# Rescheduling the output-projection ("mix") tiles and their PSUM placement at the end of the adjacency loop, and reordering the gate work around the last two strips of the second graph layer

A Trainium2 kernel in raw Bass, reviewed for correctness before it was run.

## The reference

~~~python
import numpy as np
import jax
import jax.numpy as jnp
def _softmax(x, axis=-1):
    return jax.nn.softmax(x, axis=axis)
def _gelu(x):
    return jax.nn.gelu(x, approximate=True)
def _silu(x):
    return jax.nn.silu(x)
def _sigmoid(x):
    return jax.nn.sigmoid(x)
def _layernorm(x, axis=-1, eps=1e-05):
    m = jnp.mean(x, axis=axis, keepdims=True)
    v = jnp.var(x, axis=axis, keepdims=True)
    return (x - m) / jnp.sqrt(v + eps)
def _scatter_add(tgt, idx, src, axis=0):
    return tgt.at[idx].add(src)
def _segment_sum(src, seg, n):
    return jax.ops.segment_sum(src, seg, n)
kernel_name = 'mk_gps_d1_gnn_r16_ed1417'
def setup_inputs(seed: int=0):
    np.random.seed(seed)
    _w = jnp.asarray
    def _rec_inputs():
        import jax
        import jax.numpy as jnp
        _gk = jax.random.key(seed)
        x = -0.0003713 + 1 * jax.random.normal(jax.random.fold_in(_gk, 1), (3125, 256), jnp.float32)
        _s = jax.random.randint(jax.random.fold_in(_gk, 2), (25000,), 0, 3125, jnp.int32)
        _d = jax.random.randint(jax.random.fold_in(_gk, 3), (25000,), 0, 3125, jnp.int32)
        _loop = jnp.arange(3125, dtype=jnp.int32)
        src = jnp.concatenate([_s, _d, _loop])
        dst = jnp.concatenate([_d, _s, _loop])
        _o = jnp.argsort(dst, stable=True)
        src = src[_o]
        dst = dst[_o]
        edge_weight = jax.random.uniform(jax.random.fold_in(_gk, 12), (53125,), jnp.float32, 0.0, 0.999999)
        return (x, src, dst, edge_weight)
    x, src, dst, edge_weight = _rec_inputs()
    def _L0_gnn_setup():
        import jax, jax.numpy as jnp
        import numpy as np
        N = 3125
        E = 50000
        D = 256
        HD = 128
        LAYERS = 2
        HEADS = 4
        def _spmm(row, col, val, x):
            return jax.ops.segment_sum(val[:, None] * x[col], row, num_segments=N)
        key = jax.random.key(seed)
        ks = jax.random.split(key, 6)
        inputs_emb = jax.random.normal(ks[0], (N, D), dtype=jnp.float32)
        edge_row = jax.random.randint(ks[1], (E,), 0, N, dtype=jnp.int32)
        edge_col = jax.random.randint(ks[2], (E,), 0, N, dtype=jnp.int32)
        edge_val = jax.random.uniform(ks[3], (E,), dtype=jnp.float32)
        W0 = jax.random.normal(ks[4], (HD, D), dtype=jnp.float32) * (1.0 / np.sqrt(D))
        b0 = jnp.zeros((HD,), dtype=jnp.float32)
        W1 = jax.random.normal(ks[5], (HD, HD), dtype=jnp.float32) * (1.0 / np.sqrt(HD))
        b1 = jnp.zeros((HD,), dtype=jnp.float32)
        return {'inputs_emb': inputs_emb, 'W0': W0, 'b0': b0, 'W1': W1, 'b1': b1, 'edge_val': edge_val, 'edge_row': edge_row, 'edge_col': edge_col}
    _L0_gnn_all = _L0_gnn_setup()
    _L0_gnn_in = {k: v for k, v in _L0_gnn_all.items() if k in ('W0', 'b0', 'W1', 'b1')}
    del _L0_gnn_all
    def _L0_mix_setup():
        import jax, jax.numpy as jnp
        import numpy as np
        import math
        EMBED = 256
        HEADS = 4
        HEAD_DIM = EMBED // HEADS
        OUT_DIM = 256
        LN_EPS = 1e-05
        def _qkv_init(key):
            spread = math.sqrt(3.0 / EMBED)
            gain, delta = (0.01, 0.01)
            w = jax.random.uniform(key, (EMBED, EMBED), minval=-spread, maxval=spread) * gain
            return w + delta * jnp.eye(EMBED, dtype=w.dtype)
        def _layer_norm(x, g, b):
            mu = jnp.mean(x, axis=-1, keepdims=True)
            var = jnp.mean(jnp.square(x - mu), axis=-1, keepdims=True)
            return (x - mu) * jax.lax.rsqrt(var + LN_EPS) * g + b
        def _split_heads(x, B, S):
            return x.reshape(B, S, HEADS, HEAD_DIM).transpose(0, 2, 1, 3)
        key = jax.random.key(seed)
        ks = jax.random.split(key, 6)
        seq = jax.random.normal(ks[0], (4, 512, EMBED), dtype=jnp.float32)
        wq = _qkv_init(ks[1])
        wk = _qkv_init(ks[2])
        wv = _qkv_init(ks[3])
        bound = 1.0 / math.sqrt(EMBED)
        wo = jax.random.uniform(ks[4], (OUT_DIM, EMBED), minval=-bound, maxval=bound)
        bo = jax.random.uniform(ks[5], (OUT_DIM,), minval=-bound, maxval=bound)
        ln_k_g = jnp.ones((HEAD_DIM,), jnp.float32)
        ln_k_b = jnp.zeros((HEAD_DIM,), jnp.float32)
        ln_v_g = jnp.ones((HEAD_DIM,), jnp.float32)
        ln_v_b = jnp.zeros((HEAD_DIM,), jnp.float32)
        return {'seq': seq, 'wq': wq, 'wk': wk, 'wv': wv, 'wo': wo, 'bo': bo, 'ln_k_g': ln_k_g, 'ln_k_b': ln_k_b, 'ln_v_g': ln_v_g, 'ln_v_b': ln_v_b}
    _L0_mix_all = _L0_mix_setup()
    _L0_mix_in = {k: v for k, v in _L0_mix_all.items() if k in ('wq', 'wk', 'wv', 'wo', 'bo', 'ln_k_g', 'ln_k_b', 'ln_v_g', 'ln_v_b')}
    del _L0_mix_all
    def _L0_ffn_setup():
        import math
        import jax, jax.numpy as jnp
        import numpy as np
        CAPACITY_FACTOR = 1.25
        key = jax.random.key(seed)
        ks = jax.random.split(key, 5)
        B, L, D, F, E = (8, 512, 256, 1024, 8)
        h = jax.random.normal(ks[0], (B, L, D), dtype=jnp.float32)
        gate_w = jax.random.normal(ks[1], (D, E), dtype=jnp.float32) * 0.02
        gate_b = jnp.zeros((E,), dtype=jnp.float32)
        w1 = jax.random.normal(ks[2], (E, D, F), dtype=jnp.float32) * (1.0 / math.sqrt(D))
        b1 = jnp.zeros((E, F), dtype=jnp.float32)
        w2 = jax.random.normal(ks[3], (E, F, D), dtype=jnp.float32) * (1.0 / math.sqrt(F))
        b2 = jnp.zeros((E, D), dtype=jnp.float32)
        return {'h': h, 'gate_w': gate_w, 'gate_b': gate_b, 'w1': w1, 'b1': b1, 'w2': w2, 'b2': b2}
    _L0_ffn_all = _L0_ffn_setup()
    _L0_ffn_in = {k: v for k, v in _L0_ffn_all.items() if k in ('gate_w', 'gate_b', 'w1', 'b1', 'w2', 'b2')}
    del _L0_ffn_all
    return {'x': x, 'src': src, 'dst': dst, 'edge_weight': edge_weight, 'L0_gnn_W0': _L0_gnn_in['W0'], 'L0_gnn_b0': _L0_gnn_in['b0'], 'L0_gnn_W1': _L0_gnn_in['W1'], 'L0_gnn_b1': _L0_gnn_in['b1'], 'L0_mix_wq': _L0_mix_in['wq'], 'L0_mix_wk': _L0_mix_in['wk'], 'L0_mix_wv': _L0_mix_in['wv'], 'L0_mix_wo': _L0_mix_in['wo'], 'L0_mix_bo': _L0_mix_in['bo'], 'L0_mix_ln_k_g': _L0_mix_in['ln_k_g'], 'L0_mix_ln_k_b': _L0_mix_in['ln_k_b'], 'L0_mix_ln_v_g': _L0_mix_in['ln_v_g'], 'L0_mix_ln_v_b': _L0_mix_in['ln_v_b'], 'L0_ffn_gate_w': _L0_ffn_in['gate_w'], 'L0_ffn_gate_b': _L0_ffn_in['gate_b'], 'L0_ffn_w1': _L0_ffn_in['w1'], 'L0_ffn_b1': _L0_ffn_in['b1'], 'L0_ffn_w2': _L0_ffn_in['w2'], 'L0_ffn_b2': _L0_ffn_in['b2']}
def reference(x, src, dst, edge_weight, L0_gnn_W0, L0_gnn_b0, L0_gnn_W1, L0_gnn_b1, L0_mix_wq, L0_mix_wk, L0_mix_wv, L0_mix_wo, L0_mix_bo, L0_mix_ln_k_g, L0_mix_ln_k_b, L0_mix_ln_v_g, L0_mix_ln_v_b, L0_ffn_gate_w, L0_ffn_gate_b, L0_ffn_w1, L0_ffn_b1, L0_ffn_w2, L0_ffn_b2):
    import jax
    import jax.numpy as jnp
    def _L0_gnn_ref(inputs_emb, W0, b0, W1, b1, edge_val, edge_row, edge_col):
        import jax, jax.numpy as jnp
        import numpy as np
        N = 3125
        E = 50000
        D = 256
        HD = 128
        LAYERS = 2
        HEADS = 4
        def _spmm(row, col, val, x):
            return jax.ops.segment_sum(val[:, None] * x[col], row, num_segments=N)
        weights = [(W0, b0), (W1, b1)]
        h = _spmm(edge_row, edge_col, edge_val, inputs_emb)
        head_outs = []
        for _ in range(HEADS):
            outputs = h
            layer_outs = []
            for l, (W, b) in enumerate(weights):
                z = _spmm(edge_row, edge_col, edge_val, outputs)
                AxW = jax.nn.softmax(z @ W.T + b, axis=1)
                outputs = AxW if l == 0 else jnp.concatenate([AxW, AxW], axis=1)
                layer_outs.append(AxW)
            head_outs.append(jnp.concatenate(layer_outs, axis=1) + h)
        final = jnp.mean(jnp.stack(head_outs), axis=0)
        return jnp.tanh(final)
    def _L0_mix_ref(seq, wq, wk, wv, wo, bo, ln_k_g, ln_k_b, ln_v_g, ln_v_b):
        import jax, jax.numpy as jnp
        import numpy as np
        import math
        EMBED = 256
        HEADS = 4
        HEAD_DIM = EMBED // HEADS
        OUT_DIM = 256
        LN_EPS = 1e-05
        def _qkv_init(key):
            spread = math.sqrt(3.0 / EMBED)
            gain, delta = (0.01, 0.01)
            w = jax.random.uniform(key, (EMBED, EMBED), minval=-spread, maxval=spread) * gain
            return w + delta * jnp.eye(EMBED, dtype=w.dtype)
        def _layer_norm(x, g, b):
            mu = jnp.mean(x, axis=-1, keepdims=True)
            var = jnp.mean(jnp.square(x - mu), axis=-1, keepdims=True)
            return (x - mu) * jax.lax.rsqrt(var + LN_EPS) * g + b
        def _split_heads(x, B, S):
            return x.reshape(B, S, HEADS, HEAD_DIM).transpose(0, 2, 1, 3)
        B, S, _ = seq.shape
        q = _split_heads(seq @ wq.T, B, S)
        k = _split_heads(seq @ wk.T, B, S)
        v = _split_heads(seq @ wv.T, B, S)
        k = _layer_norm(k, ln_k_g, ln_k_b)
        v = _layer_norm(v, ln_v_g, ln_v_b)
        kv = jnp.einsum('bhsd,bhse->bhde', k, v) / S
        ga = jnp.einsum('bhsd,bhde->bhse', q, kv)
        ga = ga.transpose(0, 2, 1, 3).reshape(B, S, EMBED)
        return ga @ wo.T + bo
    def _L0_ffn_ref(h, gate_w, gate_b, w1, b1, w2, b2):
        import math
        import jax, jax.numpy as jnp
        import numpy as np
        CAPACITY_FACTOR = 1.25
        B, L, D = h.shape
        E = gate_w.shape[1]
        T = B * L
        C = max(1, math.ceil(CAPACITY_FACTOR * T / E))
        x = h.reshape(T, D)
        logits = x @ gate_w + gate_b
        probs = jax.nn.softmax(logits, axis=-1)
        idx = jnp.argmax(probs, axis=-1)
        prb = jnp.take_along_axis(probs, idx[:, None], axis=1)[:, 0]
        one_hot = jax.nn.one_hot(idx, E, dtype=jnp.float32)
        pos = (jnp.cumsum(one_hot, axis=0) * one_hot).sum(-1).astype(jnp.int32) - 1
        kept = pos < C
        pos_safe = jnp.where(kept, pos, C)
        buf = jnp.zeros((E, C, D), dtype=h.dtype).at[idx, pos_safe].set(x, mode='drop')
        hmid = jax.nn.relu(jnp.einsum('ecd,edf->ecf', buf, w1) + b1[:, None, :])
        ybuf = jnp.einsum('ecf,efd->ecd', hmid, w2) + b2[:, None, :]
        pos_g = jnp.minimum(pos, C - 1)
        y_tok = ybuf[idx, pos_g] * (prb * kept)[:, None]
        y = y_tok.reshape(B, L, D)
        y = jnp.nan_to_num(y, nan=0.0, posinf=10000.0, neginf=-10000.0)
        return y
    xn = _layernorm(x, axis=-1)
    x = x + _L0_gnn_ref(xn, L0_gnn_W0, L0_gnn_b0, L0_gnn_W1, L0_gnn_b1, edge_weight, src, dst) + _L0_mix_ref(xn[None], L0_mix_wq, L0_mix_wk, L0_mix_wv, L0_mix_wo, L0_mix_bo, L0_mix_ln_k_g, L0_mix_ln_k_b, L0_mix_ln_v_g, L0_mix_ln_v_b)[0]
    x = x + _L0_ffn_ref(_layernorm(x, axis=-1)[None], L0_ffn_gate_w, L0_ffn_gate_b, L0_ffn_w1, L0_ffn_b1, L0_ffn_w2, L0_ffn_b2)[0]
    return x
_drawn_inputs = setup_inputs
def setup_inputs(seed=0):
    import zlib
    import numpy as np
    out = dict(_drawn_inputs(seed))
    spreads = {'L0_gnn_b0': (0.0, 2.0),
     'L0_gnn_b1': (0.0, 2.0),
     'L0_mix_ln_k_g': (1.0, 0.6),
     'L0_mix_ln_k_b': (0.0, 0.8),
     'L0_mix_ln_v_g': (1.0, 0.6),
     'L0_mix_ln_v_b': (0.0, 0.8),
     'L0_ffn_gate_b': (0.0, 0.1),
     'L0_ffn_b1': (0.0, 0.8),
     'L0_ffn_b2': (0.0, 0.606)}
    factors = {'L0_gnn_W0': 15.929,
     'L0_gnn_W1': 64.0,
     'L0_mix_wq': 8.0,
     'L0_mix_wk': 8.0,
     'L0_mix_wv': 7.797,
     'L0_mix_wo': 7.79,
     'L0_mix_bo': 3.949}
    for name, (base, spread) in spreads.items():
        noise = np.random.default_rng([zlib.crc32(name.encode()), seed]).standard_normal(out[name].shape)
        drawn = base * np.exp(spread * noise) if base else spread * noise
        out[name] = jnp.asarray(drawn.astype(out[name].dtype))
    for name, factor in factors.items():
        out[name] = (out[name] * factor).astype(out[name].dtype)
    return out
~~~

## The kernel before

This version passed the check below.

Parts that the change does not touch are left out, as marked.

~~~python
from contextlib import ExitStack, contextmanager
import concourse.bass as bass
from concourse import mybir
from concourse.alu_op_type import AluOpType as ALU
F32 = mybir.dt.float32
BF16 = mybir.dt.bfloat16
F16 = mybir.dt.float16
I32 = mybir.dt.int32
ACT = mybir.ActivationFunctionType
AX_X = mybir.AxisListType.X
ds = bass.ds
N = 3125
E = 53125
D = 256
H = 128
P = 128
NT = 25
NE = 8
CAPX = 489
XS = 512
RES = 256 + 2
ROW = 256 + RES
NOWHERE = 1 << 20
F = 1024
NH = 8
HD = 64
FMAX = 3.4028234663852886e38
LAST = N - (NT - 1) * P
NP = NT * P
NR = NT + 1
EXTRA = NT
NG = NT * NR
EP = 125
ET = E // EP
WC = 18
C2 = WC // 2
WIN = P * WC
SW = NR * WC
GROUPS = ((0, 2), (2, 6), (6, 16), (16, 25))
KT = 5
OWN = 1024.0
MAGIC = float(1.5 * 2 ** 23)
CHUNK = 391
EPS = 1e-5
NWL = 11
XG = ((0, 7), (7, 13), (13, 19), (19, 25))
LG = ((0, 7), (7, 25))
STRIPS = [list(range(4 * k, 4 * k + 4)) for k in range(5)] + [[20, 21, 22], [23, 24]]
NS = len(STRIPS)
UNITS = [[(j, s) for s in STRIPS[k]] for k in range(NS - 1) for j in range(NT)]
UNITS += [[(j, s) for j in range(i, min(i + 2, NT)) for s in STRIPS[-1]] for i in range(0, NT, 2)]
NU = len(UNITS)
ENDW = P + LAST
ENDN = 14
NC = 32
LEAD = NT
ROOT_SEED = float(0x5F3759DF)
Z1 = STRIPS[:NS - 2] + [[20, 21], [22], [23, 24]]
NZ = len(Z1)
GATES = Z1[:NZ - 2] + [[22, 23, 24]]
NGT = len(GATES)
DOTS, DOT_TILES = 4, 2
WARM = 11
SPLIT = 25
Z_ENDS = [[min(5 * k + 5, NC) for k in range(NS)], [NC + 5 * k + 5 for k in range(NZ - 3)] + [NC + SPLIT + 1, NC + SPLIT + 6, NC + SPLIT + 8]]
def gate_of(k):
    return min(k, NGT - 1)
def freed(g):
    return g + 1 if g < NC + SPLIT else g + 2
def strip_of(u):
    return min(u // NT, NS - 1)
def width(tiles):
    return sum(P if t < NT - 1 else LAST for t in tiles)
def strip_with(t):
    return min(t // 4, NS - 2) if t < STRIPS[-1][0] else NS - 1
def chunk_of(u):
    return u // 5 if u < NT * (NS - 1) else NC - 2 + (u - NT * (NS - 1)) // (ENDN // 2)
def first_unit(n):
    return 5 * n if n < NC - 2 else NT * (NS - 1) + (n - NC + 2) * (ENDN // 2)
def last_unit(n):
    return first_unit(n + 1) - 1 if n < NC - 1 else NU - 1
def place_of(u):
    return u % 5 * 512 if u < NT * (NS - 1) else (u - first_unit(chunk_of(u))) * 2 * ENDW
def chunk_width(n):
    return 5 * 512 if n < NC - 2 else ENDW * (ENDN if n == NC - 2 else NT - ENDN)
def strip_end(k):
    return NT * (k + 1) - 1 if k < NS - 1 else NU - 1
KV_LAG = 5
HOT_IT, BUILD_IT, APPLY_IT = 2, 3, 4
HN_AT = {}
for _t in range(NT - 2):
    _k, _i = _t // 4, _t % 4
    HN_AT[NT * _k + 30 + (5 * _i if _k < 5 else _i)] = _t
MIX_AT = {40 + 4 * _m: _m for _m in range(NT - 3)}
KV_AT, T1_AT, M_AT, FOUND_AT = 33, 37, 39, 60
def ge(eng, semaphore, value):
    if not isinstance(value, int) or value > 0:
        eng.wait_ge(semaphore, value)
def graph_program(nc, a, out):
    ctx = ExitStack()
    with ctx:
        def sb(name, shape, dt=F32):
            return ctx.enter_context(nc.sbuf_tensor(name, shape, dt))
        def sem(name):
            return ctx.enter_context(nc.semaphore(name))
        def dram(name, shape, dt=F32):
            return nc.dram_tensor(name, shape, dt, kind="Internal").ap()
        adj_dram = dram("adj_dram", [NC, P, 5 * 512])
        xbuf_dram = dram("xbuf_dram", [NE * XS, D])
        rbuf_dram = dram("rbuf_dram", [NE * XS, RES])
        XX = sb("XX", [P, NT, ROW])
        XN, X1 = XX[:, :, 0:D], XX[:, :, D:2 * D]
        kp, ids = XX[:, :, 2 * D], XX[:, :, 2 * D + 1].bitcast(I32)
        XT = sb("XT", [P, 2, NP])
        HB = sb("HB", [P, NT, D])
        RY = sb("RY", [P, 6450])
        RING = sb("RING", [P, 5, 2560])
        W = sb("W", [P, 4096])
        hb = HB[:, :, :].rearrange("p t d -> p (t d)")
        xtf = XT[:, :, :].rearrange("p c n -> p (c n)")
        ring = RING[:, :, :].rearrange("p s n -> p (s n)")
        src_w = hb[:, 0:450].bitcast(I32)
# ... lines 123 to 138 left out
        Y = RY[:, 3250:6450].rearrange("p (t n) -> p t n", n=H)
        ohk = [RY[:, 3250 + 1152 * i:4402 + 1152 * i].bitcast(BF16) for i in range(2)]
        V = W[:, 0:2340].bitcast(BF16).rearrange("p (b n) -> p b n", b=2)
# ... lines 142 to 167 left out
        KC = [ring[:, 5120 + 512 * i:5632 + 512 * i] for i in range(5)] + [RY[:, 5554:6066]]
# ... lines 169 to 223 left out
        M = W[:, 3364:3876].rearrange("p (c n) -> p c n", c=2)
# ... lines 225 to 229 left out
        OHS = gate[:, 100:204].bitcast(BF16).rearrange("p (t e) -> p t e", e=NE)
# ... lines 231 to 240 left out
        ones_b = sb("ones_b", [P, P], BF16)
        sidx = sb("sidx", [P, NT], I32)
        zpad = sb("zpad", [P, 1])
        bst = sb("bst", [P, NT, 6])
        lnm = sb("lnm", [P, NT])
        lnr = sb("lnr", [P, NT])
        lna = sb("lna", [P, NT])
        lnb = sb("lnb", [P, NT])
        ps = ctx.enter_context(nc.psum_tensor("ps", [P, 8, 512], F32))
        BUILD = (0, 1)
        ACC = 3
        KVACC = 2
        RANK = 5
        MISC = 6
        PROD = 7
        HNB = 5
        MIXB = 6
        TURN = (2, 7)
        mix_bank = lambda m: MIXB if m < NT - 2 else ACC + m - (NT - 2)
        XTB = 3
        LGB = 5
        CNB = 6
        s_dst = sem("s_dst")
        s_x = [sem(f"s_xg{g}") for g in range(len(XG))]
        s_kvw = sem("s_kvw")
        s_blk = sem("s_blk")
        s_cen = sem("s_cen")
        s_fill = sem("s_fill")
        s_cast = sem("s_cast")
        s_prepared = sem("s_prepared")
        s_constb = sem("s_constb")
        s_zero = sem("s_zero")
        s_blank = sem("s_blank")
        s_const = sem("s_const")
        s_constv = sem("s_constv")
        s_cnt0 = sem("s_cnt0")
        s_tot0 = sem("s_tot0")
# ... lines 278 to 393 left out
        def _(sp):
# ... lines 395 to 403 left out
            for g, (t0, t1) in enumerate(GROUPS):
# ... lines 405 to 421 left out
                for x in {0: (1, 2, 3)}.get(g, ()):
                    t0, last = XG[x][0], min(XG[x][1], NT - 1)
                    sp.dma_start(X1[:, t0:last, :], a["x"][t0 * P:last * P, :].rearrange("(j p) d -> p j d", p=P)).then_inc(s_x[x], 16)
                    if XG[x][1] == NT:
                        sp.wait_ge(s_zero, 1)
                        sp.dma_start(X1[0:LAST, last, :], a["x"][last * P:N, :]).then_inc(s_x[x], 16)
            sp.wait_ge(s_zero, 3)
            for i in range(8):
# ... lines 430 to 483 left out
            def before(t0, t1):
                last = min(t1, NT - 1)
                sp.dma_start(out[t0 * P:last * P, :].rearrange("(t p) d -> p t d", p=P), X1[:, t0:last, :]).then_inc(s_pre, 16)
                if t1 == NT:
                    sp.dma_start(out[last * P:N, :], X1[0:LAST, last, :]).then_inc(s_pre, 16)
            for l in (0, 1):
                for q in range(NC):
# ... lines 491 to 531 left out
        def _(gp):
            gp.iota(ints[:, 0:NT], pattern=[[P, NT]], base=0, channel_multiplier=0).then_inc(s_const, 1)
            gp.memset(ones_f[:, :], 1.0).then_inc(s_const, 1)
            gp.memset(X1[:, NT - 1, :], 0.0).then_inc(s_zero, 1)
            gp.iota(ids, pattern=[[P, NT]], base=0, channel_multiplier=1).then_inc(s_zero, 1)
            gp.iota(ints[:, 32:32 + P], pattern=[[1, P]], base=0, channel_multiplier=0).then_inc(s_const, 1)
# ... lines 538 to 577 left out
            for j in range(NT):
                gp.wait_ge(s_xn, j + 1)
                gp.wait_ge(s_bmm, 37 + 4 * j)
                gp.tensor_tensor(X1[:, j, :], X1[:, j, :], bo_b[:, :], ALU.add).then_inc(s_bo, 1)
            gp.wait_ge(s_rounds, 1)
            with more_rounds(gp):
# ... lines 584 to 615 left out
        def _(act):
            half = lambda name: a[name].rearrange("(r p) n -> p r n", p=P)
            act.wait_ge(s_const, 2)
            nc.scalar.activation(rsum[:, 0, 0:1], ones_f[:, 0:1], ACT.Sqrt)
            act.dma_start(X1[:, 0:XG[0][1], :], a["x"][0:XG[0][1] * P, :].rearrange("(j p) d -> p j d", p=P)).then_inc(s_x[0], 16)
            act.dma_start(wk_n, half("L0_mix_wk")).then_inc(s_kvw, 16)
            act.dma_start(wv_n, half("L0_mix_wv")).then_inc(s_kvw, 16)
# ... lines 623 to 627 left out
            def others_out():
                act.wait_ge(s_wt, 2)
                for to, bank in ((woT, ps[:, 3, :].rearrange("p (r n) -> p r n", r=2)), (W0T[:, :, :], ps[:, 4, 0:2 * P].rearrange("p (r n) -> p r n", r=2)),
                                 (W1T[:, :], ps[:, 4, 2 * P:3 * P]), (b1T[:, :, :], ps[:, 4, 3 * P:3 * P + 64].rearrange("p (f e) -> p f e", e=NE))):
                    nc.scalar.copy(to, bank).then_inc(s_wtc, 1)
            def roots(g):
                t = slice(*LG[g])
                act.wait_ge(s_var, g + 1)
                nc.scalar.activation(lnr[:, t], lnb[:, t], ACT.Sqrt).then_inc(s_root, 1)
            def normal(j):
                act.wait_ge(s_rstd, 1 if j < LG[0][1] else 2)
                nc.scalar.activation(XN[:, j, :], X1[:, j, :], ACT.Identity, bias=lnb[:, j:j + 1], scale=lnr[:, j:j + 1]).then_inc(s_xn, 1)
            def cast(g):
                t0, t1 = GROUPS[g]
# ... lines 642 to 647 left out
            def turned(j):
                act.wait_ge(s_turned, j + 1)
                nc.scalar.copy(XT[:, :, j * P:(j + 1) * P], ps[:, MISC, D:2 * D].rearrange("p (c n) -> p c n", c=2)).then_inc(s_xt, 1)
            def squares(m):
                g, i = m // KT, m % KT
# ... lines 653 to 674 left out
            def evac(u):
# ... lines 676 to 680 left out
                act.wait_ge(s_bmm, u + 1)
                nc.scalar.copy(RING[:, n % 2, at:at + w], ps[:, u % 2, 0:w]).then_inc(s_bev, 1)
                if u == last_unit(n):
                    act.wait_ge(s_bev, u + 1)
                    w = chunk_width(n)
                    act.dma_start(adj_dram[n, :, 0:w], RING[:, n % 2, 0:w]).then_inc(s_ast[n % 2], 16)
            def strip_out(k):
                w = width(STRIPS[k])
                act.wait_ge(s_app, strip_end(k) + 1)
                ge(act, s_hnt, 4 * (k - 1))
                nc.scalar.copy(hTs[k % 2][:, 0, 0:w], ps[:, ACC, 0:w]).then_inc(s_hevA, 1)
            roots(0)
            act.wait_ge(s_wt, 1)
# ... lines 694 to 725 left out
            strip_out(NS - 1)
            def zout(l, k):
                w = width((STRIPS, Z1)[l][k])
                act.wait_ge(s_zc, Z_ENDS[l][k])
# ... lines 730 to 745 left out
            def xtout(k):
# ... lines 747 to 752 left out
                for b in range(i0 // 2, (i0 + n + 1) // 2):
                    i, w = max(i0, 2 * b), min(i0 + n, 2 * b + 2)
                    last = nc.scalar.copy(xtb[g % 2][:, i:w, :], ps[:, XTB + b, (i - 2 * b) * D:(w - 2 * b) * D].rearrange("p (t n) -> p t n", n=D))
                last.then_inc(s_xtb, 1)
# ... lines 757 to 761 left out
            for k in range(NS):
                zout(0, k)
                ex(0, k)
                tanh(0, k)
            zout(1, 0)
            for k in range(1, NZ - 2):
                if k >= 2:
                    exp8(k - 2)
                ex(1, k - 1)
                tanh(1, k - 1)
                xtout(k - 1)
                zout(1, k)
            ka, kb, kc = NZ - 3, NZ - 2, NZ - 1
            ex(1, ka)
            tanh(1, ka)
            exp8(ka - 1)
            xtout(ka)
            zout(1, kb)
            ex(1, kb)
            tanh(1, kb)
            exp8(ka)
            xtout(kb)
            zout(1, kc)
            ex(1, kc)
            tanh(1, kc)
            xtout(kc)
            act.wait_ge(s_nb, 1)
            for j in GATES[NGT - 1]:
                last = nc.scalar.activation(XN[:, j, :], X1[:, j, :], ACT.Identity, bias=nr[:, 3, j:j + 1], scale=nr[:, 1, j:j + 1])
            last.then_inc(s_xn2, 1)
            exp8(NGT - 1)
            def hidden(e):
                for f in range(8):
                    act.wait_ge(s_hid, 8 * e + f + 1)
                    if f == 0:
                        ge(act, s_y, 4 * e)
                    nc.scalar.activation(hmT[:, f, 0:CAPX], ps[:, 2 + f % 3, 0:CAPX], ACT.Relu, bias=b1T[:, f, e:e + 1]).then_inc(s_hidv, 1)
            act.wait_ge(s_disp, 16 * NT)
            for q in (2, 3):
                act.dma_start(xbs[32 * q:32 * q + 32, 0, :, :], xbuf_dram[0:XS, :].rearrange("(b j) (q f) -> q j b f", j=32, q=4)[q]).then_inc(s_tok[0], 16)
            for e in range(NE):
                hidden(e)
        @block.vector
        def _(dve):
# ... lines 806 to 840 left out
            link(v.tensor_scalar(base_f, ps[0:1, 0, 0:NT], 25.0, -25.0, ALU.mult, ALU.add))
            v.tensor_scalar(base_i[:, :], base_f, 0.0, float(E - WIN), ALU.max, ALU.min).then_inc(s_base, 1)
            dve.wait_ge(s_const, 9)
            dve.wait_ge(s_blk, 3)
# ... lines 845 to 891 left out
            def slot(j):
                b = j % 2
                rk = rank[:, j * WC:(j + 1) * WC]
                dve.wait_ge(s_rank, j + 1)
                v.tensor_reduce(rk, ps[:, RANK, 0:SW].rearrange("p (s c) -> p c s", c=WC), AX_X, ALU.max).then_inc(s_ranked, 1)
                dve.wait_ge(s_ranked, j + 1)
                ge(dve, s_slotted, j - 1)
# ... lines 899 to 924 left out
            def hots(u):
# ... lines 926 to 936 left out
                if u < LEAD:
                    v.tensor_tensor(h[:, :, 0:n, :], iota_n[:, :].unsqueeze(1).unsqueeze(1).to_broadcast([P, 2, n, P]),
                                    recs[:, 0:2, j * NR + s:j * NR + s + n].unsqueeze(3).to_broadcast([P, 2, n, P]), ALU.is_equal).then_inc(s_hot, 1)
                    return
                if u < NT * (NS - 1):
                    grid = lambda f: recs[:, f, j * NR + s:j * NR + s + n].unsqueeze(2).to_broadcast([P, n, P])
                    every = iota_n[:, :].unsqueeze(1).to_broadcast([P, n, P])
                    block = lambda a: h[:, a, 0:n, :]
                else:
                    grid = lambda f: recs[:, f, :].rearrange("p (t g) -> p t g", g=NR)[:, j:j + n // 2, s:s + 2].unsqueeze(3).to_broadcast([P, n // 2, 2, P])
                    every = iota_n[:, :].unsqueeze(1).unsqueeze(1).to_broadcast([P, n // 2, 2, P])
                    block = lambda a: h[:, a, 0:n, :].rearrange("p (t g) n -> p t g n", g=2)
                v.tensor_tensor(block(0), every, grid(0), ALU.is_equal).then_inc(s_eq, 1)
                v.tensor_tensor(block(1), every, grid(1), ALU.is_equal)
                dve.wait_ge(s_eq, u + 1 - LEAD)
                v.tensor_tensor(block(0), block(0), grid(2), ALU.mult).then_inc(s_hot, 1)
            def strip_out(k):
                w = width(STRIPS[k])
                dve.wait_ge(s_app, strip_end(k) + 1)
                ge(dve, s_hnt, 4 * (k - 1))
                v.tensor_copy(hTs[k % 2][:, 1, 0:w], ps[:, ACC + 1, 0:w]).then_inc(s_hevD, 1)
            def hn_out(t):
                dve.wait_ge(s_hnt, t + 1)
                v.tensor_copy(HB[:, t, :], ps[:, HNB, 0:D])
                v.tensor_copy(Y[:, t, :], ps[:, HNB, D:D + H]).then_inc(s_hrd, 1)
            def mixed(m):
                dve.wait_ge(s_mixp, m + 1)
                dve.wait_ge(s_bo, m + 1)
                v.tensor_tensor(X1[:, m, :], X1[:, m, :], ps[:, mix_bank(m), 0:D], ALU.add).then_inc(s_mrd, 1)
            heads = lambda x: x.rearrange("p (h d) -> p h d", d=HD)
            g_v = gvb[:, 0, :].unsqueeze(1).to_broadcast([P, 2, HD])
            b_v = gvb[:, 1, :].unsqueeze(1).to_broadcast([P, 2, HD])
            kv_t, kv_u = heads(sq[:, 0:P]), heads(sq[:, P:2 * P])
            def kv_scaled(c):
                dve.wait_ge(s_kvt, NT)
                dve.wait_ge(s_vtot, 1)
                k2 = heads(kvp[:, c, :])
                link(v.tensor_tensor(k2, heads(ps[:, KVACC, c * (P + 1):c * (P + 1) + P]), g_v, ALU.mult))
                link(v.tensor_copy(kvc[:, c:c + 1], ps[:, KVACC, c * (P + 1) + P:(c + 1) * (P + 1)]))
                link(v.tensor_scalar(kv_t, b_v, kvc[:, c:c + 1], None, ALU.mult))
                link(v.tensor_tensor(k2, k2, kv_t, ALU.add))
                link(v.tensor_scalar(k2, k2, cols[:, 1:2], None, ALU.mult))
            def kv_summed(c):
                k2 = heads(kvp[:, c, :])
                link(v.tensor_tensor(kv_t, heads(ps[:, PROD, c * P:(c + 1) * P]), g_v, ALU.mult))
                link(v.tensor_scalar(kv_u, b_v, float(N), None, ALU.mult))
                link(v.tensor_tensor(kv_t, kv_t, kv_u, ALU.add))
# ... lines 984 to 988 left out
            def stats(x):
                dve.wait_ge(s_x[x], 16 if XG[x][1] < NT else 32)
                for j in range(*XG[x]):
                    v.bn_stats(bst[:, j, :], X1[:, j, :]).then_inc(s_stats, 1)
            def variances(g):
                dve.wait_ge(s_stats, LG[g][1])
# ... lines 995 to 1007 left out
            for it in range(NU + 8):
# ... lines 1009 to 1035 left out
                if it == FOUND_AT + 4:
                    dve.wait_ge(s_found, 2)
                    for c in range(2):
                        v.scalar_tensor_tensor(out=gate_w[:, c, :], in0=ps[:, PROD, NE:2 * NE], scalar=-1.0 / D, in1=gate_w[:, c, :], op0=ALU.mult, op1=ALU.add).then_inc(s_gwc, 1)
                    link(v.tensor_scalar(prow[:, :], ps[0:1, PROD, 0:1], float(E), 1.0, ALU.is_lt, ALU.add))
                    v.tensor_copy(rounds[:, :], prow[:, :]).then_inc(s_rounds, 1)
                if it in (KV_AT, KV_AT + 2):
                    kv_scaled((it - KV_AT) // 2)
                if it in (KV_AT + 1, KV_AT + 3):
                    kv_summed((it - KV_AT) // 2)
                if it == T1_AT + 1:
                    dve.wait_ge(s_t1, 1)
                    v.tensor_copy(t1s, ps[:, MIXB, :].rearrange("p (c n) -> p c n", c=2)).then_inc(s_t1v, 1)
                if it == M_AT + 1:
                    dve.wait_ge(s_m, 1)
                    v.tensor_copy(M[:, :, :], ps[:, PROD, :].rearrange("p (c n) -> p c n", c=2)).then_inc(s_mv, 1)
                if it - 3 in HN_AT:
                    hn_out(HN_AT[it - 3])
                if it - 3 in MIX_AT:
                    mixed(MIX_AT[it - 3])
            strip_out(NS - 1)
            mixed(NT - 3)
            hn_out(NT - 2)
            mixed(NT - 2)
            hn_out(NT - 1)
            mixed(NT - 1)
            with more_rounds(dve):
                dve.wait_ge(s_app, NU)
                for i in range(2):
                    dve.wait_ge(s_ast[i], 16 * NC // 2)
                dve.wait_ge(s_mixp, NT)
                dve.wait_ge(s_hevA, NS)
                dve.wait_ge(m_iota, 1)
                v.tensor_copy(e_iota, e_int)
                v.memset(e_tile, 0.0)
                dve.wait_ge(m_load, 48)
                v.tensor_copy(e_srcf, e_src)
                v.tensor_copy(e_dstf, e_dst).then_inc(m_prep, 1)
                dve.wait_ge(m_prep, 1)
                dve.sem_inc(m_add, 1)
                with dve.Fori(0, NT) as j:
                    with dve.Fori(0, ET) as c:
                        dve.wait_ge(m_mm, j * ET + c + 1)
                        v.tensor_scalar(e_dot, iota_n[0:EP, :], e_dstf[:, ds(c, 1)], e_val[:, ds(c, 1)], ALU.is_equal, ALU.mult)
# ... lines 1080 to 1087 left out
                dve.sem_inc(m_hrd, 1)
                def strip(k, w, chunks):
                    dve.wait_ge(m_app, chunks)
                    v.tensor_copy(hTs[0][:, :, 0:w * P], ps[:, ACC:ACC + 2, 0:w * P]).then_inc(m_hev, 1)
                    for i in range(w):
                        t = k * 4 + i
# ... lines 1094 to 1096 left out
                with dve.Fori(0, NS - 1) as k:
                    strip(k, 4, k * 5 + 6)
                strip(NS - 1, 1, 33)
                dve.wait_ge(m_hrd, NT + 1)
            for k in range(NS):
                b, n = k % 2, len(STRIPS[k])
                t = slice(STRIPS[k][0], STRIPS[k][0] + n)
                dve.wait_ge(s_zt[0], k + 1)
                v.tensor_reduce(nmx[:, b, 0:n], ps[:, TURN[b], 0:n * P].rearrange("p (t n) -> p t n", n=P), AX_X, ALU.max, negate=True).then_inc(s_nm[0], 1)
                dve.wait_ge(s_ex[0], k + 1)
                link(v.reciprocal(rrec[:, b, 0:n], rsum[:, b, 0:n]))
# ... lines 1108 to 1114 left out
            def biased(k):
                b, n = k % 2, len(Z1[k])
                dve.wait_ge(s_zt[1], k + 1)
                link(v.tensor_tensor(ebuf[b][:, 0:n, :], ps[:, TURN[b], 0:n * P].rearrange("p (t n) -> p t n", n=P),
                                     gb1_b[:, :].unsqueeze(1).to_broadcast([P, n, P]), ALU.add))
                v.tensor_reduce(nmx[:, b, 0:n], ebuf[b][:, 0:n, :], AX_X, ALU.max, negate=True).then_inc(s_nm[1], 1)
            def summed(k):
                b, n = k % 2, len(Z1[k])
# ... lines 1123 to 1128 left out
            def finished(k):
                b, n, t = k % 2, len(Z1[k]), span(k)
                dve.wait_ge(s_tanh[1], k + 1)
                v.tensor_tensor(X1[:, t, H:D], X1[:, t, H:D], tbuf[b][:, 0:n, :], ALU.add).then_inc(s_x1, 1)
            def moments(k):
                dve.wait_ge(s_x1, k + 1)
# ... lines 1135 to 1184 left out
            def slotted(k):
# ... lines 1186 to 1192 left out
                link(v.tensor_tensor(td, td, OH8[:, t, :], ALU.mult))
                v.tensor_reduce(sidx[:, t], td, AX_X, ALU.max).then_inc(s_slot, 1)
            def prob(k):
                t = block_of(k)
# ... lines 1197 to 1279 left out
        def _(pe):
# ... lines 1281 to 1359 left out
            def apply(u):
                k = strip_of(u)
                w = width(STRIPS[k])
                at = RING[:, chunk_of(u) % 2, place_of(u):]
                pe.wait_ge(s_bev, u + 1)
                if UNITS[u][0][0] == 0:
                    ge(pe, s_hevA, k)
                    ge(pe, s_hevD, k)
                for i, j in enumerate(sorted({j for j, _ in UNITS[u]})):
                    for dd in range(2):
                        last = nc.tensor.matmul(ps[:, ACC + dd, 0:w], XN[:, j, dd * H:(dd + 1) * H], at[:, i * w:(i + 1) * w], start=(j == 0), stop=True, skip_group_check=True)
                last.then_inc(s_app, 1)
            def hidden_node(t):
                k = strip_with(t)
                pe.wait_ge(s_hevA, k + 1)
                pe.wait_ge(s_hevD, k + 1)
                ge(pe, s_hrd, t)
                nodes(hTs[k % 2], t - STRIPS[k][0])
                last_of_nodes[0].then_inc(s_hnt, 1)
            last_of_nodes = [None]
            def nodes(ht, i):
                c0, c1 = (ht[:, c, i * P:(i + 1) * P] for c in range(2))
                flip(ps[:, HNB, 0:P], c0)
                flip(ps[:, HNB, P:2 * P], c1)
                nc.tensor.matmul(ps[:, HNB, D:D + H], c0, W0T[:, 0, :], start=True, stop=False, skip_group_check=True)
                last_of_nodes[0] = nc.tensor.matmul(ps[:, HNB, D:D + H], c1, W0T[:, 1, :], start=False, stop=True, skip_group_check=True)
            def mix(m):
                pe.wait_ge(s_mv, 1)
                if m < NT - 2:
                    ge(pe, s_mrd, m)
                for c in range(2):
                    last = nc.tensor.matmul(ps[:, mix_bank(m), 0:D], XT[:, c, m * P:(m + 1) * P], M[:, c, :], start=(c == 0), stop=(c == 1))
                last.then_inc(s_mixp, 1)
            turn(0)
            pe.wait_ge(s_wtc, 2)
            for it in range(NU + 4):
                if it < NT:
                    product(it)
                if it < NT:
                    ranks(it)
                if it == 2:
                    others()
                if it == APPLY_IT:
                    pe.wait_ge(s_wtc, 6)
                if 1 <= it <= NT:
                    slots(it - 1)
                if it == FOUND_AT + 1:
                    pe.wait_ge(s_found, 1)
                    pe.wait_ge(s_mv, 1)
                    for c in range(2):
                        nc.tensor.matmul(ps[:, PROD, NE:2 * NE], ones_f[:, :], gate_w[:, c, :], start=(c == 0), stop=(c == 1))
                    nc.tensor.matmul(ps[0:1, PROD, 0:1], found[:, :], ones_f[:, 0:1], start=True, stop=True).then_inc(s_found, 1)
                if 0 <= it - BUILD_IT < NU:
                    build(it - BUILD_IT)
# ... lines 1414 to 1417 left out
                if it == NT + KV_LAG:
                    pe.wait_ge(s_vsum, NT)
                    pe.wait_ge(s_sq, NT)
                    nc.tensor.matmul(ps[:, PROD, 0:D], ones_f[:, :], vacc, start=True, stop=True).then_inc(s_vtot, 1)
                if it == T1_AT:
                    pe.wait_ge(s_kvp, 4)
                    for c in range(2):
                        last = nc.tensor.matmul(ps[:, MIXB, c * D:(c + 1) * D], kvp[:, c, :], wq_n[:, c, :], start=True, stop=True)
                    last.then_inc(s_t1, 1)
                if it == M_AT:
                    pe.wait_ge(s_t1v, 1)
                    for i in range(2):
                        for c in range(2):
                            last = nc.tensor.matmul(ps[:, PROD, i * D:(i + 1) * D], t1s[:, c, i * P:(i + 1) * P], woT[:, c, :], start=(c == 0), stop=(c == 1))
                    last.then_inc(s_m, 1)
                if 0 <= it - APPLY_IT < NU:
                    apply(it - APPLY_IT)
                if it in HN_AT:
                    hidden_node(HN_AT[it])
                if it in MIX_AT:
                    mix(MIX_AT[it])
            mix(NT - 3)
            hidden_node(NT - 2)
            mix(NT - 2)
            hidden_node(NT - 1)
            mix(NT - 1)
            with more_rounds(pe):
                pe.wait_ge(s_hrd, NT)
                pe.wait_ge(s_mrd, NT)
                pe.sem_inc(m_mm, 1)
                pe.sem_inc(m_app, 1)
                def edges(start):
                    for q in range(8):
                        last = nc.tensor.matmul(ps[:, q, 0:CHUNK], e_dot, e_row[:, q * CHUNK:(q + 1) * CHUNK], start=start, stop=True, skip_group_check=True)
                    last.then_inc(m_mm, 1)
                with pe.Fori(0, NT) as j:
                    pe.wait_ge(m_add, j + 1)
                    pe.wait_ge(m_pair, j * ET + 1)
                    edges(True)
                    with pe.Fori(1, ET) as c:
                        pe.wait_ge(m_pair, j * ET + c + 1)
                        edges(False)
                pe.wait_ge(m_add, NT + 1)
                def rows(w, tiles, loaded, across=512, first=0):
                    pe.wait_ge(m_chunk, loaded)
                    for i, j in enumerate(tiles):
                        for dd in range(2):
                            last = nc.tensor.matmul(ps[:, ACC + dd, 0:w], XN[:, j, dd * H:(dd + 1) * H], e_chunk[:, i * across + first:i * across + first + w],
                                                    start=(j == 0), stop=True, skip_group_check=True)
                    last.then_inc(m_app, 1)
# ... lines 1468 to 1482 left out
                pe.wait_ge(m_hrd, NT + 1)
            def strip(l, k, inserts):
                tiles = (STRIPS, Z1)[l][k]
                w = width(tiles)
                o = ps[:, k % 2, 0:w]
                first, across, per = tiles[0] % 4 * P, 4 * P, 5
                if tiles == STRIPS[-1]:
                    first, across, per = 0, ENDW, ENDN
                shared, again = l == 1 and k == NZ - 3, l == 1 and k == NZ - 2
                if k >= 2:
                    pe.wait_ge(s_zev[l], k - 1)
# ... lines 1494 to 1497 left out
                for j in range(NT):
                    i = j % per
                    g = l * NC + 5 * strip_with(tiles[0]) + j // per
                    if i == 0 and not again:
                        pe.wait_ge(s_ald[g % 5], 16 * (g // 5 + 1))
                    if k == 0:
                        if l == 0:
                            pe.wait_ge(s_hrd, j + 1)
                        else:
                            pe.wait_ge(s_sm[0], strip_with(j) + 1)
                    last = nc.tensor.matmul(o, (Y if l == 0 else S0)[:, j, :], RING[:, slot_of[g % 5], i * across + first:i * across + first + w],
                                            start=(j == 0), stop=(j == NT - 1), skip_group_check=True)
                    if j == NT - 1 or i == per - 1 and not shared:
                        last.then_inc(s_zc, 1)
                    for f in inserts.get(j, ()):
                        f()
            def turns(l, k):
                b = k % 2
                pe.wait_ge(s_zev[l], k + 1)
                if k >= 2:
                    pe.wait_ge(s_ex[0] if l == 0 else s_nm[1], k - 1)
                elif l == 1:
                    pe.wait_ge(s_ex[0], NS - 1 + k % 2)
                for i in range(len((STRIPS, Z1)[l][k])):
                    o, z = ps[:, TURN[b], i * P:(i + 1) * P], zts[b][:, i * P:(i + 1) * P]
                    last = flip(o, z) if l == 0 else nc.tensor.matmul(o, z, W1T[:, :], start=True, stop=True)
                last.then_inc(s_zt[l], 1)
            def gate_turn(k):
                pe.wait_ge(s_x1, k + 1)
                ge(pe, s_xtb, k)
                for j in Z1[k][DOT_TILES if k < DOTS else 0:]:
                    i = j - GATES[gate_of(k)][0]
                    for c in range(2):
                        last = flip(ps[:, XTB + i // 2, i % 2 * D + c * P:i % 2 * D + (c + 1) * P], X1[:, j, c * P:(c + 1) * P])
                last.then_inc(s_gturn, 1)
            def logits(k):
                g = gate_of(k)
                pe.wait_ge(s_xtb, k + 1)
# ... lines 1536 to 1541 left out
                last.then_inc(s_lg, 1)
            def counts(k):
                n, t0 = len(GATES[k]), GATES[k][0]
                pe.wait_ge(s_one8, k + 1)
                ge(pe, s_cntr, k)
                o = ps[:, CNB, 0:n * NE]
                onehot = lambda m: OH8[:, t0:t0 + m, :].rearrange("p t e -> p (t e)")
                nc.tensor.matmul(o, upto_b[:, :], onehot(n), start=True, stop=False, skip_group_check=True)
                if n > 3:
# ... lines 1551 to 1555 left out
                nc.tensor.matmul(o, ones_b[:, :], base_b[:, :].unsqueeze(1).to_broadcast([P, n, NE]), start=False, stop=False, skip_group_check=True)
                nc.tensor.matmul(o, ones_b[:, :], sums, start=False, stop=True, skip_group_check=True).then_inc(s_cnt, 1)
            def later(f, *args):
                return lambda: f(*args)
            for k in range(NS):
                strip(0, k, {7: [later(turns, 0, k - 1)]} if k else {})
            turns(0, NS - 1)
            ka, kb, kc = NZ - 3, NZ - 2, NZ - 1
            for k in range(ka):
                inserts = {}
                if k >= 2:
                    inserts[2] = [later(logits, k - 2)]
                    inserts[15] = [later(counts, k - 2)]
                if k >= 1:
                    inserts[5] = [later(turns, 1, k - 1)]
                    inserts[23] = [later(gate_turn, k - 1)]
                strip(1, k, inserts)
            strip(1, ka, {1: [later(logits, ka - 2)], 3: [later(turns, 1, ka - 1)], 15: [later(counts, ka - 2)], 21: [later(gate_turn, ka - 1)]})
            strip(1, kb, {3: [later(turns, 1, ka)], 4: [later(logits, ka - 1)], 14: [later(counts, ka - 1)], 22: [later(gate_turn, ka)]})
            strip(1, kc, {4: [later(turns, 1, kb)], 5: [later(logits, ka)], 21: [later(counts, ka), later(gate_turn, kb)]})
            turns(1, kc)
            logits(kb)
            gate_turn(kc)
            logits(kc)
            counts(NGT - 1)
            def up(e, s):
                pe.wait_ge(s_wl[s], 80 * (e // 2 + 1))
                for f in range(8):
                    ge(pe, s_hidv, 8 * e + f - 2)
                    for c in range(2):
                        if f == 0:
                            pe.wait_ge(s_xbv, 2 * e + c + 1)
                        last = nc.tensor.matmul(ps[:, 2 + f % 3, 0:CAPX], w1s[s][:, c, f * P:(f + 1) * P], xbT[:, s, c, 0:CAPX],
                                                start=(c == 0), stop=(c == 1))
                    last.then_inc(s_hid, 1)
            def down(e, s):
                for c in range(4):
                    n = min(P, CAPX - c * P)
                    ge(pe, s_yv, 4 * e + c - 1)
                    o = ps[0:n, 5 + c % 2, 0:D]
# ... lines 1596 to 1606 left out
_INS = ["x", "src", "dst", "edge_weight", "L0_gnn_W0", "L0_gnn_b0", "L0_gnn_W1", "L0_gnn_b1", "L0_mix_wq", "L0_mix_wk", "L0_mix_wv",
        "L0_mix_wo", "L0_mix_bo", "L0_mix_ln_k_g", "L0_mix_ln_k_b", "L0_mix_ln_v_g", "L0_mix_ln_v_b", "L0_ffn_gate_w", "L0_ffn_gate_b",
        "L0_ffn_w1", "L0_ffn_b1", "L0_ffn_w2", "L0_ffn_b2"]
def kernel(**inputs):
# ... lines 1611 to 1615 left out
    for name in _INS:
        v = np.ascontiguousarray(inputs[name])
        arrays[f"in_{name}"] = v
        aps[name] = nc.dram_tensor(f"in_{name}", v.shape, mybir.dt.from_np(v.dtype), kind="ExternalInput").ap()
    out = nc.dram_tensor("out_0", (N, D), F32, kind="ExternalOutput").ap()
# ... lines 1621 to 1624 left out
~~~

## The change

The change takes six of the 25 mix products out of the busy build/apply loop, so that nine now run as a burst at its end, when most PSUM banks are idle. Each held product gets its own 256-column half of a bank, so TensorE need not wait for VectorE between them. A wait on `s_mrd` in the first two `turns` protects the two banks that `turns` uses again. In the second layer, `counts`, `gate_turn` and the last `zout` move so that the final strip is evacuated and turned sooner.

~~~diff
--- before.py
+++ after.py
@@ -90,9 +90,10 @@
 HN_AT = {}
 for _t in range(NT - 2):
     _k, _i = _t // 4, _t % 4
     HN_AT[NT * _k + 30 + (5 * _i if _k < 5 else _i)] = _t
-MIX_AT = {40 + 4 * _m: _m for _m in range(NT - 3)}
+HELD = 16
+MIX_AT = {40 + 4 * _m: _m for _m in range(HELD)}
 KV_AT, T1_AT, M_AT, FOUND_AT = 33, 37, 39, 60
 def ge(eng, semaphore, value):
     if not isinstance(value, int) or value > 0:
         eng.wait_ge(semaphore, value)
@@ -255,9 +256,12 @@
         PROD = 7
         HNB = 5
         MIXB = 6
         TURN = (2, 7)
-        mix_bank = lambda m: MIXB if m < NT - 2 else ACC + m - (NT - 2)
+        HELD_AT = ((MIXB, 0), (MIXB, D), (KVACC, 0), (KVACC, D), (PROD, 0), (PROD, D), (ACC, 0), (ACC, D), (ACC + 1, 0))
+        def mix_out(m):
+            bank, at = HELD_AT[max(m - HELD, 0)]
+            return ps[:, bank, at:at + D]
         XTB = 3
         LGB = 5
         CNB = 6
         s_dst = sem("s_dst")
@@ -778,11 +782,11 @@
             xtout(ka)
             zout(1, kb)
             ex(1, kb)
             tanh(1, kb)
+            zout(1, kc)
             exp8(ka)
             xtout(kb)
-            zout(1, kc)
             ex(1, kc)
             tanh(1, kc)
             xtout(kc)
             act.wait_ge(s_nb, 1)
@@ -961,9 +965,9 @@
                 v.tensor_copy(Y[:, t, :], ps[:, HNB, D:D + H]).then_inc(s_hrd, 1)
             def mixed(m):
                 dve.wait_ge(s_mixp, m + 1)
                 dve.wait_ge(s_bo, m + 1)
-                v.tensor_tensor(X1[:, m, :], X1[:, m, :], ps[:, mix_bank(m), 0:D], ALU.add).then_inc(s_mrd, 1)
+                v.tensor_tensor(X1[:, m, :], X1[:, m, :], mix_out(m), ALU.add).then_inc(s_mrd, 1)
             heads = lambda x: x.rearrange("p (h d) -> p h d", d=HD)
             g_v = gvb[:, 0, :].unsqueeze(1).to_broadcast([P, 2, HD])
             b_v = gvb[:, 1, :].unsqueeze(1).to_broadcast([P, 2, HD])
             kv_t, kv_u = heads(sq[:, 0:P]), heads(sq[:, P:2 * P])
@@ -1053,13 +1057,14 @@
                     hn_out(HN_AT[it - 3])
                 if it - 3 in MIX_AT:
                     mixed(MIX_AT[it - 3])
             strip_out(NS - 1)
-            mixed(NT - 3)
+            mixed(HELD)
             hn_out(NT - 2)
-            mixed(NT - 2)
+            mixed(HELD + 1)
             hn_out(NT - 1)
-            mixed(NT - 1)
+            for m in range(HELD + 2, NT):
+                mixed(m)
             with more_rounds(dve):
                 dve.wait_ge(s_app, NU)
                 for i in range(2):
                     dve.wait_ge(s_ast[i], 16 * NC // 2)
@@ -1384,12 +1389,11 @@
                 nc.tensor.matmul(ps[:, HNB, D:D + H], c0, W0T[:, 0, :], start=True, stop=False, skip_group_check=True)
                 last_of_nodes[0] = nc.tensor.matmul(ps[:, HNB, D:D + H], c1, W0T[:, 1, :], start=False, stop=True, skip_group_check=True)
             def mix(m):
                 pe.wait_ge(s_mv, 1)
-                if m < NT - 2:
-                    ge(pe, s_mrd, m)
+                ge(pe, s_mrd, min(m, HELD))
                 for c in range(2):
-                    last = nc.tensor.matmul(ps[:, mix_bank(m), 0:D], XT[:, c, m * P:(m + 1) * P], M[:, c, :], start=(c == 0), stop=(c == 1))
+                    last = nc.tensor.matmul(mix_out(m), XT[:, c, m * P:(m + 1) * P], M[:, c, :], start=(c == 0), stop=(c == 1))
                 last.then_inc(s_mixp, 1)
             turn(0)
             pe.wait_ge(s_wtc, 2)
             for it in range(NU + 4):
@@ -1435,13 +1439,14 @@
                 if it in HN_AT:
                     hidden_node(HN_AT[it])
                 if it in MIX_AT:
                     mix(MIX_AT[it])
-            mix(NT - 3)
+            mix(HELD)
             hidden_node(NT - 2)
-            mix(NT - 2)
+            mix(HELD + 1)
             hidden_node(NT - 1)
-            mix(NT - 1)
+            for m in range(HELD + 2, NT):
+                mix(m)
             with more_rounds(pe):
                 pe.wait_ge(s_hrd, NT)
                 pe.wait_ge(s_mrd, NT)
                 pe.sem_inc(m_mm, 1)
@@ -1513,8 +1518,10 @@
                         f()
             def turns(l, k):
                 b = k % 2
                 pe.wait_ge(s_zev[l], k + 1)
+                if l == 0 and k < 2:
+                    pe.wait_ge(s_mrd, NT)
                 if k >= 2:
                     pe.wait_ge(s_ex[0] if l == 0 else s_nm[1], k - 1)
                 elif l == 1:
                     pe.wait_ge(s_ex[0], NS - 1 + k % 2)
@@ -1570,11 +1577,13 @@
                     inserts[5] = [later(turns, 1, k - 1)]
                     inserts[23] = [later(gate_turn, k - 1)]
                 strip(1, k, inserts)
             strip(1, ka, {1: [later(logits, ka - 2)], 3: [later(turns, 1, ka - 1)], 15: [later(counts, ka - 2)], 21: [later(gate_turn, ka - 1)]})
-            strip(1, kb, {3: [later(turns, 1, ka)], 4: [later(logits, ka - 1)], 14: [later(counts, ka - 1)], 22: [later(gate_turn, ka)]})
-            strip(1, kc, {4: [later(turns, 1, kb)], 5: [later(logits, ka)], 21: [later(counts, ka), later(gate_turn, kb)]})
+            strip(1, kb, {3: [later(turns, 1, ka)], 4: [later(logits, ka - 1)]})
+            strip(1, kc, {4: [later(counts, ka - 1)], 6: [later(gate_turn, ka)], 13: [later(turns, 1, kb), later(logits, ka)]})
             turns(1, kc)
+            counts(ka)
+            gate_turn(kb)
             logits(kb)
             gate_turn(kc)
             logits(kc)
             counts(NGT - 1)
~~~

## The check

The check is the build for the chip, then a run in the instruction-level simulator with its race detector on. The run must end, and the outputs must be finite and agree with the reference within bounds. The ways it can end:

A. it passes
B. a data race: two accesses to the same memory (SBUF, PSUM or DRAM) that nothing orders, a PSUM bank conflict among them
C. a semaphore race: a wait that different increments can meet, or an increment or clear that is not ordered with a wait and can change what the wait sees
D. deadlock or hang: instructions wait on each other for ever, whether the build finds the cycle, the simulator stops, or the run times out
E. NaN or inf turns up in an output or on the way
F. wrong values: finite, but they differ from the reference by more than the check allows
G. a read of memory that was never written or still holds another tile's data, or an access out of bounds
H. the build refuses the kernel: no space, an operand or instruction that the hardware rules do not allow, or a check of the builder such as low-precision accumulation
I. the chip stops the program with an error

## The review, before the run

**Held mix tiles in PSUM (highest risk).** `HELD_AT` has nine entries for m = 16..24, and `max(m - HELD, 0)` gives 0..8, so indices are in range. No two held tiles share bytes, but four pairs share a bank:
- 16 and 17 in bank 6
- 18 and 19 in bank 2
- 20 and 21 in bank 7
- 22 and 23 in bank 3

TensorE writes through `mix`; VectorE reads through `mixed`. The only back-pressure is `ge(pe, s_mrd, min(m, HELD))`, which stays at 16 for every held tile. It covers `mixed(0..15)` and nothing later.

**Pair 18/19.** After `hidden_node(NT - 1)`, TensorE runs `mix(18)`..`mix(24)` with no further effective wait. VectorE runs `mixed(17)`, `hn_out(24)`, `mixed(18)`.
- `mixed(18)` starts once `s_mixp` reaches 19, when `mix(18)` completes.
- TensorE then goes straight into `mix(19)`, into columns 256..511 of the same bank 2 on all partitions.
- No semaphore orders the `mixed(18)` read against the `mix(19)` write.

They should also overlap in time. The operands are fp32 with 256 columns and two contraction steps, so a mix takes at least as long as the two short `hn_out(24)` copies or one 256-column add. VectorE is therefore ready about when `mix(18)` ends. Pairs 20/21 and 22/23 repeat the pattern.

**Pair 16/17.** `hidden_node(23)` waits for `s_hevD` at 7, but `mixed(16)` comes after that increment in VectorE order. `mix(17)` into bank 6 is therefore unordered with the read of bank 6. The four matmuls between probably separate them in time.

The Trainium skill's PSUM page says different engines collide on the same bank and 32-partition quadrant even at disjoint columns, and advises guarding by bank, not address. The old code obeyed this: `ge(pe, s_mrd, m)` serialised bank 6, and the last two tiles had banks 3 and 4 to themselves.

**Other ordering of those banks: safe.**
- Banks 3 and 4: `hidden_node(23)` waits for both `s_hevA` and `s_hevD` at 7.
- Bank 2 was last read by `kv_scaled`, before `s_kvp`.
- Bank 7 was last read at `FOUND_AT + 4`, earlier in VectorE order than `s_hevD` = 7.
- Reuse as `TURN`: both first `turns` wait for `s_mrd` at `NT`.

**Written bits: safe.** Each mix group closes before the next `start` in its bank. `T1_AT` and `M_AT` already fill two halves this way.

**Counts: safe.** m = 0..15 run in the loop and 16..24 after it, in the same order on both engines. `s_mixp` and `s_mrd` each reach 25. `mixed(15)` runs at VectorE iteration 103, so the wait for 16 is met. The largest `s_bo` gate is 37 + 96 = 133, below NU = 163.

**Second-layer order (ka, kb, kc = 5, 6, 7).**
- `strip(1, 7)` starts on `s_zev[1]` = 6, meaning `zout(1, 5)`.
- `gate_turn(5)` at j = 6 releases `xtout(5)`, which precedes `zout(1, 6)`; `turns(1, 6)` waits for that at j = 13.
- `logits(5)` then has `s_xtb` = 6.
- `zout(1, 7)` precedes `xtout(6)`, and `turns(1, 7)` precedes `gate_turn(6)`, so no cycle closes there.
- `Z_ENDS` stays 58, 63, 65, because strip increments are untouched.
- `ex(1, 6)` implies `turns(1, 6)`, so `zts[1]` is free for `zout(1, 7)`.

The omitted VectorE gate order leaves a small deadlock doubt. `XT` and `M` are read later for tiles 16..21, but tile 24 was already last, so only a partial early reuse in omitted code could hurt.

**Numerics and shapes.** The sums and the 256-column slices are unchanged.

**Least trust:** `ge(pe, s_mrd, min(m, HELD))` together with paired half-banks in `HELD_AT`. A pass would need a detector that ignores disjoint columns of one bank.

Chances: A 0.26, B 0.63, C 0.02, D 0.05, E 0.01, F 0.01, G 0.01, H 0.005, I 0.005.
Forecast: B.

## The result

The version failed with a data race.

~~~text
PsumBankConflict: PSUM bank conflict (core 0): DVE READ(ps) and the earlier PE WRITE(ps) both use PSUM bank 6, partitions 0-31, and nothing orders them: the earlier instruction is PE instruction #1850 and engine DVE is only synchronized with PE instructions through #1844. Two engines may not access one 2048-byte PSUM bank within the same 32-partition quadrant at the same time, reads included and whether or not their bytes overlap (here partitions 0-127 on PE and 0-127 on DVE): the bank is one single-ported RAM per partition and the hardware does not arbitrate. On trn2 the NEFF runs to completion and NRT reports TRAINIUM_NC_ERROR_TYPE_PSUM_COLLISION (NRT_EXEC_COMPLETED_WITH_ERR, code 1004), a colliding read can return corrupted data and a colliding Activation or DVE write is mostly dropped; measured for every pairing of a PE write, an Activation read or write and a DVE read or write in one block, clean across quadrants and across banks. Order the two with a semaphore wait, or put them on different banks. (neuron-cc's scheduler fences such pairs, in a pass concourse does not run; Tile serializes the accesses to each PSUM bank.)
Prior Instruction I-8806 :  PE Matmult out=[dt.float32@ps_set+3328:[[4096, 128], [1, 256]]] in=[dt.float32@W_set+3620:[[4096, 128], [1, 256]], dt.float32@XT_set+5376:[[6400, 128], [1, 128]]] start_tensor_calc=False stop_tensor_calc=True tile_size=(128, 128) tile_position=(0, 0)  update:S[s_mixp]++1
Current Instruction I-4568 : DVE TensorTensor wait:S[s_bo]>=17 out=[dt.float32@XX_set+8480:[[12850, 128], [1, 256]]] in=[dt.float32@XX_set+8480:[[12850, 128], [1, 256]], dt.float32@ps_set+3072:[[4096, 128], [1, 256]]] op=AluOpType.add  update:S[s_mrd]++1
~~~

## The repair

A later version passed the same check. Against the failing version:

~~~diff
--- before.py
+++ after.py
@@ -255,18 +255,20 @@
         MISC = 6
         PROD = 7
         HNB = 5
         MIXB = 6
         TURN = (2, 7)
         HELD_AT = ((MIXB, 0), (MIXB, D), (KVACC, 0), (KVACC, D), (PROD, 0), (PROD, D), (ACC, 0), (ACC, D), (ACC + 1, 0))
         def mix_out(m):
             bank, at = HELD_AT[max(m - HELD, 0)]
             return ps[:, bank, at:at + D]
+        def mixes_to_bank(m):
+            return m + 1 if m < HELD else max(n for n in range(HELD, NT) if HELD_AT[n - HELD][0] == HELD_AT[m - HELD][0]) + 1
         XTB = 3
         LGB = 5
         CNB = 6
         s_dst = sem("s_dst")
         s_x = [sem(f"s_xg{g}") for g in range(len(XG))]
         s_kvw = sem("s_kvw")
         s_blk = sem("s_blk")
         s_cen = sem("s_cen")
         s_fill = sem("s_fill")
@@ -958,19 +960,19 @@
                 w = width(STRIPS[k])
                 dve.wait_ge(s_app, strip_end(k) + 1)
                 ge(dve, s_hnt, 4 * (k - 1))
                 v.tensor_copy(hTs[k % 2][:, 1, 0:w], ps[:, ACC + 1, 0:w]).then_inc(s_hevD, 1)
             def hn_out(t):
                 dve.wait_ge(s_hnt, t + 1)
                 v.tensor_copy(HB[:, t, :], ps[:, HNB, 0:D])
                 v.tensor_copy(Y[:, t, :], ps[:, HNB, D:D + H]).then_inc(s_hrd, 1)
             def mixed(m):
-                dve.wait_ge(s_mixp, m + 1)
+                dve.wait_ge(s_mixp, mixes_to_bank(m))
                 dve.wait_ge(s_bo, m + 1)
                 v.tensor_tensor(X1[:, m, :], X1[:, m, :], mix_out(m), ALU.add).then_inc(s_mrd, 1)
             heads = lambda x: x.rearrange("p (h d) -> p h d", d=HD)
             g_v = gvb[:, 0, :].unsqueeze(1).to_broadcast([P, 2, HD])
             b_v = gvb[:, 1, :].unsqueeze(1).to_broadcast([P, 2, HD])
             kv_t, kv_u = heads(sq[:, 0:P]), heads(sq[:, P:2 * P])
             def kv_scaled(c):
                 dve.wait_ge(s_kvt, NT)
                 dve.wait_ge(s_vtot, 1)
@@ -1052,23 +1054,21 @@
                     v.tensor_copy(t1s, ps[:, MIXB, :].rearrange("p (c n) -> p c n", c=2)).then_inc(s_t1v, 1)
                 if it == M_AT + 1:
                     dve.wait_ge(s_m, 1)
                     v.tensor_copy(M[:, :, :], ps[:, PROD, :].rearrange("p (c n) -> p c n", c=2)).then_inc(s_mv, 1)
                 if it - 3 in HN_AT:
                     hn_out(HN_AT[it - 3])
                 if it - 3 in MIX_AT:
                     mixed(MIX_AT[it - 3])
             strip_out(NS - 1)
-            mixed(HELD)
             hn_out(NT - 2)
-            mixed(HELD + 1)
             hn_out(NT - 1)
-            for m in range(HELD + 2, NT):
+            for m in range(HELD, NT):
                 mixed(m)
             with more_rounds(dve):
                 dve.wait_ge(s_app, NU)
                 for i in range(2):
                     dve.wait_ge(s_ast[i], 16 * NC // 2)
                 dve.wait_ge(s_mixp, NT)
                 dve.wait_ge(s_hevA, NS)
                 dve.wait_ge(m_iota, 1)
                 v.tensor_copy(e_iota, e_int)
~~~

## Which parts matter

Each of these was run through the same check:

- only the part of the repair at lines 264 to 264 (from `XTB = 3`) of the failing version: failed with a data race, as before
- only the part of the repair at lines 1061 to 1065 (from `mixed(HELD)`) of the failing version: failed with a data race, as before
- the repair without its part at lines 967 to 967 (from `dve.wait_ge(s_mixp, m + 1)`) of the failing version: failed with a data race, as before
- the repair without its part at lines 1061 to 1065 (from `mixed(HELD)`) of the failing version: passed the check

## Why

The fault lies in three lines of the failing version taken together; the diff adds the first two and leaves the third as it was. `HELD_AT` gives two tiles the two halves of one bank. In `mix`, `ge(pe, s_mrd, min(m, HELD))` stops at 16 for every held tile. In `mixed`, `dve.wait_ge(s_mixp, m + 1)` waits only for the tile's own product.

The message fits tiles 16 and 17 in bank 6.
- **The write:** it goes to `ps_set+3328` = 6 × 512 + 256, the upper half of bank 6. Its operands are `W_set+3620` = 3364 + 256, which is `M[:, 1, :]`, and `XT_set+5376` = 3200 + 17 × 128. That is the second matmul of `mix(17)`, the one that increments `s_mixp`.
- **The read:** it starts at `ps_set+3072`, the lower half of bank 6. It waits for `s_bo` at 17 and works on `XX_set+8480` = 16 × 514 + 256. That is `mixed(16)`.

After its loop TensorE runs `mix(16)`, `hidden_node(23)`, `mix(17)`. VectorE runs `strip_out(6)`, then `mixed(16)`. `mixed(16)` waits for `s_mixp` at 17, which orders it after `mix(16)` and no further.

From the end of `mix(16)` to the end of `mix(17)` there are two flips, two matmuls in `nodes` and two matmuls of the mix. That makes six instructions if `flip`, whose body is left out, issues one each. Six before #1850 is #1844, the last PE instruction the message says VectorE is synchronized with.

In the other direction, `hidden_node(23)` waits for `s_hevD` at 7, which `strip_out(6)` gives before `mixed(16)`. The `s_mrd` wait of 16 covers `mixed(0)` to `mixed(15)`. So neither access waits for the other. Their columns are disjoint, but the rule is per bank and quadrant.

The cure is the helper `mixes_to_bank` together with its use, `dve.wait_ge(s_mixp, mixes_to_bank(m))`. Tiles 16 and 17 now wait for 18, tiles 18 and 19 for 20, 20 and 21 for 22, 22 and 23 for 24, and 24 for 25. Every held product of a bank has landed before VectorE reads any of it. No later mix goes into that bank, so TensorE still needs no wait between held tiles. This is real semaphore order and does not merely quiet the check.

The runs confirm the split. The helper alone is never called and fails. The repair without the changed wait also fails. The repair without the reordered VectorE tail passes, so that reorder is not needed to pass the check. It does not deadlock there: `mix(17)` follows `hidden_node(23)`, which needs `s_hrd` at 23, and `hn_out(22)` supplies that inside the loop.

The reorder alone still failed with a data race. By the code it already orders `mixed(16)` after `mix(17)`, because `hn_out(24)` then comes first and waits for `hidden_node(24)`, which follows `mix(17)` on TensorE. This points to a second unordered pair, most likely 18/19 in bank 2. That run's message is not printed, so this is an inference.

The passing version keeps the moved `counts`, `gate_turn` and `zout` and the added `s_mrd` wait in `turns`, so none of them caused the failure. The evidence does not show whether the two accesses in bank 6 overlapped in simulated time. The message says only that nothing orders them.

## On a chip

It could do harm: the Trainium skill's PSUM page says that a TensorE write and a VectorE read of one bank and quadrant at the same moment, even at disjoint columns, end the run with status 1004 and mostly give the reader wrong data. Whether these accesses would meet in time on a chip is not shown, so the harm depends on timing.

## The review in hindsight

The review forecast B and named the cause: `ge(pe, s_mrd, min(m, HELD))` together with half-bank pairs in `HELD_AT`. The deciding step was to judge each pair by bank instead of by columns, and to see that the `s_mrd` wait stays at 16 for every held tile.

Its real flaw is the ranking of the pairs. It found 16/17 unordered, then gave it less weight: "The four matmuls between probably separate them in time." Separation in time is not what the message goes by. The detector reported exactly this pair, with the PE write as the earlier access and the reason "nothing orders them". No semaphore ties `mixed(16)` to `mix(17)` in either direction, and that was enough. The space given to matching the durations of a mix and an add for 18/19 was not needed for the verdict. The closing remark held up: the message says that such accesses conflict whether or not their bytes overlap, and these two use disjoint columns.

## What to carry to other kernels

When a change packs two results into one PSUM bank to remove waits, check every producer and reader pair by bank and quadrant, not by columns. The reader of the first half must be ordered with the write of the second half in one direction or the other. If the producer should not stall, let the reader wait until the last write of the burst to its bank is counted, and check that the next use of that bank waits for the reader. Work between two accesses on different engines does not order them; look for the semaphore wait that does, direct or through other instructions.
